# A change to a kernel

A Trainium2 kernel in raw Bass. Each change is traced through the code before it is run; then its result is given, and at the end why.

## The kernel

This version passes the check below. Parts that the changes do not touch are left out, as marked.

~~~python
from contextlib import ExitStack
from math import comb
import concourse.bass as bass
from concourse import mybir
from concourse.alu_op_type import AluOpType as ALU
ACT = mybir.ActivationFunctionType
AX = mybir.AxisListType
F32 = mybir.dt.float32
F32R = mybir.dt.float32r
P = 128
STEPS = 8
DT = 1.0 / STEPS
# ... lines 13 to 15 left out
SPLIT = 3
PAIR = 2
class Split:
    def __init__(self, hi, lo):
        self.hi, self.lo = hi, lo
# ... lines 21 to 24 left out
def as_f32(ap):
    return ap.bitcast(F32)
def split_matmul(pe, out, w, x, start, stop, shared=False):
    pe.matmul(out, w.hi, x.hi, start=start, stop=False, skip_group_check=shared)
    pe.matmul(out, w.hi, x.lo, start=False, stop=False, skip_group_check=shared)
    return pe.matmul(out, w.lo, x.hi, start=False, stop=stop, skip_group_check=shared)
def wait_some(eng, sem, value):
    if not isinstance(value, int) or value > 0:
        eng.wait_ge(sem, value)
def apart(eng, passed):
    eng.sem_inc(passed)
def build(nc, x, adj, alpha, w, d, fc_w, fc_b, l1_w, l1_blin, l1_b, w1, b1, g1, be1, w2, b2, g2, be2,
          wg0, bg0, wg1, bg1, wih, whh, bih, bhh, out):
    B, N, D = x.shape
    KT = N // P
# ... lines 40 to 44 left out
    x_rows = x.rearrange("b (k p) d -> b p k d", p=P)
    out_rows = out.rearrange("b (k p) d -> b p k d", p=P)
    top = ExitStack()
    with top:
        def sb(ctx, name, shape, dt=F32):
            return ctx.enter_context(nc.sbuf_tensor(name, shape, dt))[:]
        def sb_split(ctx, name, shape):
            return Split(sb(ctx, name + "_hi", shape, F32R), sb(ctx, name + "_lo", shape, F32R))
        def sem(name):
            return top.enter_context(nc.semaphore(name))
        bank_a = [top.enter_context(nc.psum_tensor(f"bank_a{i}", [P, 512], F32))[:] for i in range(4)]
        bank_b = [top.enter_context(nc.psum_tensor(f"bank_b{i}", [P, 512], F32))[:] for i in range(4)]
        X = sb(top, "X", [P, KT, B, D])
        ident = sb(top, "ident", [P, P])
        pow_half = sb(top, "pow_half", [P, 8])
        passed = sem("passed")
        adj_rows = sb(top, "adj_rows", [P, KT, N])
        phase_a(nc, sb, sb_split, sem, passed, bank_a, bank_b, X, ident, pow_half, adj_rows, x_rows, adj,
# ... lines 63 to 66 left out
        phase_b(nc, sb, sb_split, sem, passed, bank_a, bank_b, X, ident, pow_half, adj_rows, at, Y2, bn2,
                w1, b1, g1, be1, w2, b2, g2, be2, B, N, D, KT, PAIRS, HID)
        phase_c(nc, sb, sb_split, sem, passed, bank_a, bank_b, X, ident, pow_half, at, Y2, bn2,
                wg0, bg0, wg1, bg1, wih, whh, bih, bhh, out_rows, B, N, D, KT, PAIRS, SKIP, GATES)
class Norm:
    def __init__(self, sb, ctx, sem, passed, name, rows, KT):
        self.passed = passed
        self.stats = sb(ctx, name + "_stats", [P, PAIR * KT, 6])
        self.mv = sb(ctx, name + "_mv", [P, PAIR * KT, 2])
        self.var = sb(ctx, name + "_var", [P, PAIR * KT])
        self.neg_mean = sb(ctx, name + "_neg_mean", [P, PAIR * KT])
        self.rstd = sb(ctx, name + "_rstd", [P, PAIR * KT])
        self.shift = sb(ctx, name + "_shift", [P, PAIR * KT])
        self.rows = rows
        self.tiles = [(k, b) for k in range(KT) for b in range(PAIR)]
        self.has_stats, self.has_mv, self.has_var = sem(name + "_has_stats"), sem(name + "_has_mv"), sem(name + "_has_var")
        self.has_rstd, self.has_shift, self.has_rows = sem(name + "_has_rstd"), sem(name + "_has_shift"), sem(name + "_has_rows")
    def tile(self, X, pair, k, b):
        return X[:, k, bass.ds(pair * PAIR + b, 1), :].rearrange("p a d -> p (a d)")
    def statistics(self, dve, X, pair, n):
        apart(dve, self.passed)
        for t, (k, b) in enumerate(self.tiles):
            last = dve.bn_stats(self.stats[:, t, :], self.tile(X, pair, k, b))
        last.then_inc(self.has_stats, 1)
        dve.wait_ge(self.has_stats, n + 1)
        apart(dve, self.passed)
        for t in range(len(self.tiles)):
            last = dve.bn_aggr(self.mv[:, t, :], self.stats[:, t, :])
        last.then_inc(self.has_mv, 1)
        dve.wait_ge(self.has_mv, n + 1)
        dve.tensor_scalar(self.neg_mean[:, :], self.mv[:, :, 0], -1.0, None, ALU.mult)
        dve.tensor_scalar(self.var[:, :], self.mv[:, :, 1], LN_EPS, None, ALU.add).then_inc(self.has_var, 1)
    def scales(self, pool, pow_half, n):
        pool.wait_ge(self.has_var, n + 1)
        pool.tensor_tensor(self.rstd[:, :], self.var[:, :], pow_half[:, :], ALU.pow).then_inc(self.has_rstd, 1)
        pool.wait_ge(self.has_rstd, n + 1)
        pool.tensor_tensor(self.shift[:, :], self.neg_mean[:, :], self.rstd[:, :], ALU.mult).then_inc(self.has_shift, 1)
    def normalise(self, act, X, pair, n):
        act.wait_ge(self.has_shift, n + 1)
        for t, (k, b) in enumerate(self.tiles):
            last = act.activation(self.rows[:, k, b, :], self.tile(X, pair, k, b), ACT.Identity,
                                  bias=self.shift[:, t:t + 1], scale=self.rstd[:, t:t + 1])
        last.then_inc(self.has_rows, 1)
    def normalise_dve(self, dve, X, pair, n):
        dve.wait_ge(self.has_shift, n + 1)
        for t, (k, b) in enumerate(self.tiles):
            last = dve.tensor_scalar(self.rows[:, k, b, :], self.tile(X, pair, k, b),
                                     self.rstd[:, t:t + 1], self.shift[:, t:t + 1], ALU.mult, ALU.add)
        last.then_inc(self.has_rows, 1)
def phase_a(nc, sb, sb_split, sem, passed, bank_a, bank_b, X, ident, pow_half, adj_rows, x_rows, adj,
            alpha, w, d, fc_w, fc_b, l1_w, l1_blin, l1_b, B, N, D, KT, PAIRS):
    ctx = ExitStack()
    with ctx:
        m_t = [None] + [sb_split(ctx, f"m{i}_t", [P, KT, N]) for i in (1, 2, 3)]
        R = sb_split(ctx, "R", [P, STEPS + 1, D])
        g_bias = sb(ctx, "g_bias", [P, SPLIT, N])
# ... lines 123 to 129 stand in the diff
            l1_raw = sb(tmp, "l1_raw", [P, D])
            d_col = sb(tmp, "d_col", [P, 1])
            fcb_col = sb(tmp, "fcb_col", [P, 1])
            alpha_col = sb(tmp, "alpha_col", [P, KT])
            gain = sb(tmp, "gain", [P, KT])
            keep = sb(tmp, "keep", [P, KT])
# ... lines 136 to 138 left out
            powers = sb(tmp, "powers", [P, STEPS + 1, 2 * D + 1])
            r_sum = sb(tmp, "r_sum", [P, STEPS + 1, D])
            r_bias = sb(tmp, "r_bias", [P, STEPS + 1])
            m_rows = sb(tmp, "m_rows", [P, KT, N])
            m_split = sb_split(tmp, "m_split", [P, KT, N])
            ones = sb(tmp, "ones", [P, P], F32R)
            ones_f = sb(tmp, "ones_f", [P, P])
            has_ident, has_exp = sem("has_ident"), sem("has_exp")
            has_m_rows, m_rows_hi = sem("has_m_rows"), sem("m_rows_hi")
            has_m_split = sem("has_m_split")
            has_ones = sem("has_ones")
            v_filled, v_drained = sem("v_filled"), sem("v_drained")
            m_filled, m_hi, m_drained = sem("m_filled"), sem("m_hi"), sem("m_drained")
            u_filled, link_s, r_hi = sem("u_filled"), sem("setup_link"), sem("r_hi")
# ... lines 153 to 159 stand in the diff
                with nc.allow_non_contiguous_dma(reason="parameter columns"):
                    sp.dma_start(w_raw[:, :], w).then_inc(small_in, 16)
                    sp.dma_start(d_col[:, :], d.rearrange("(p a) -> p a", a=1)).then_inc(small_in, 16)
                    sp.dma_start(alpha_col[:, :], alpha.rearrange("(k p) -> p k", p=P)).then_inc(small_in, 16)
                    sp.dma_start(adj_rows[:, :, :], adj.rearrange("(k p) n -> p k n", p=P)).then_inc(adj_in, 16)
                    sp.dma_start(fc_raw[:, :], fc_w).then_inc(small_in, 16)
                    sp.dma_start(fcb_col[:, :], fc_b.rearrange("(p a) -> p a", a=1)).then_inc(small_in, 16)
# ... lines 167 to 173 stand in the diff
            def _(pool):
                pool.memset(pow_half[:, :], -0.5)
                pool.memset(ident[:, :], 0.0).then_inc(has_ident, 1)
# ... lines 177 to 182 stand in the diff
                act.activation(gain[:, :], alpha_col[:, :], ACT.Exp, scale=-1.0).then_inc(has_exp, 1)
                act.activation(w_l1.hi[:, :], l1_raw[:, :], ACT.Copy).then_inc(w_hi, 1)
                for k in range(KT):
                    act.wait_ge(has_m_rows, k + 1)
                    act.activation(m_split.hi[:, k, :], m_rows[:, k, :], ACT.Copy).then_inc(m_rows_hi, 1)
# ... lines 188 to 195 stand in the diff
                pe.wait_ge(has_ident, 2)
                pe.transpose(bank_b[2][:, 0:D], w_raw[:, :], ident[:, :]).then_inc(v_filled, 1)
                pe.wait_ge(v_drained, 1)
                pe.matmul(bank_b[3][:, 0:D], wd_t[:, :], w_t[:, :], start=True, stop=True).then_inc(v_filled, 1)
                def v_round(i):
                    pe.wait_ge(v_drained, i + 2)
                    v_i = ident[:, :] if i == 0 else powers[:, i - 1, 0:D]
                    bank = bank_b[i % 2]
                    pe.matmul(bank[:, 0:D], v1[:, :], v_i, start=True, stop=True)
                    pe.matmul(bank[:, D:2 * D], fc_raw[:, :], v_i, start=True, stop=True)
# ... lines 206 to 211 stand in the diff
                        for nt in range(KT):
                            last = pe.transpose(bank_a[f % 4][:, nt * P:(nt + 1) * P],
                                                m_rows[:, nt, mt * P:(mt + 1) * P], ident[:, :])
                    else:
                        pe.wait_ge(m_drained, KT * (power - 1))
# ... lines 217 to 222 stand in the diff
                for f in range(KT):
# ... lines 224 to 239 stand in the diff
                def link(ins):
                    done[0] += 1
                    ins.then_inc(link_s, 1)
                    dve.wait_ge(link_s, done[0])
                link(dve.memset(ones_f[:, :], 1.0))
                dve.tensor_copy(ones[:, :], ones_f[:, :]).then_inc(has_ones, 1)
                dve.wait_ge(small_in, 8 * 16)
                link(dve.tensor_scalar(d_col[:, :], d_col[:, :], 0.0, 1.0, ALU.max, ALU.min))
                dve.wait_ge(has_exp, 1)
                link(dve.tensor_scalar(gain[:, :], gain[:, :], 1.0, None, ALU.add))
                link(dve.reciprocal(gain[:, :], gain[:, :]))
                link(dve.tensor_scalar(gain[:, :], gain[:, :], 0.5 * DT, None, ALU.mult))
                link(dve.tensor_scalar(keep[:, :], gain[:, :], -1.0, 1.0 - DT, ALU.mult, ALU.add))
                dve.wait_ge(v_filled, 1)
                dve.tensor_copy(w_t[:, :], bank_b[2][:, 0:D])
                dve.tensor_scalar(wd_t[:, :], bank_b[2][:, 0:D], d_col[:, 0:1], None, ALU.mult).then_inc(v_drained, 1)
                dve.wait_ge(adj_in, 16)
                dve.wait_ge(has_ident, 2)
                for k in range(KT):
                    link(dve.tensor_scalar(m_rows[:, k, :], adj_rows[:, k, :], gain[:, k:k + 1], None, ALU.mult))
                    blk = m_rows[:, k, k * P:(k + 1) * P]
# ... lines 261 to 266 stand in the diff
                last.then_inc(has_m_split, 1)
                def v_drain(i):
                    dve.wait_ge(v_filled, i + 3)
                    dve.tensor_copy(powers[:, i, :], bank_b[i % 2][:, 0:2 * D + 1]).then_inc(v_drained, 1)
                def m_drain(f):
# ... lines 272 to 313 stand in the diff
        hn_t = sb_split(ctx, "hn_t", [P, PAIR, N])
        h_t = sb_split(ctx, "h_t", [P, PAIR, N])
        scores = sb(ctx, "scores", [P, KT, N])
        h_full = scores
        probs = sb(ctx, "probs", [P, KT, N])
        probs_t = sb_split(ctx, "probs_t", [P, KT, N])
        out_t = sb(ctx, "out_t", [P, N])
        neg_max = sb(ctx, "neg_max", [P, PAIR, KT])
# ... lines 322 to 330 stand in the diff
        has_inv, o_filled, o_drained = sem("has_inv"), sem("out_filled"), sem("out_drained")
        A, A_BANKS, A_SPLITS = 18, 3, 10
        C, C_BANKS, C_SPLITS = 24, 4, 14
        banks_0, banks_1, bank_out = bank_a[:3], [bank_a[3]] + bank_b[:3], bank_b[3]
        SCORES, PROBS, OUT = (6, 14), (10, 19), (18, 23)
        def power_of(f):
            return (0, f) if f < 2 else ((f - 2) % 2 + 1, (f - 2) // 2)
        with nc.Block() as block:
            @block.tensor
            def _(pe):
                def a_slot(i, f):
                    pe.wait_ge(a_drained, A * i + f + 1)
# ... lines 343 to 346 left out
                def transpose_tiles(bank, tiles):
                    for k, tile in enumerate(tiles):
                        last = pe.transpose(bank[:, k * P:(k + 1) * P], tile, ident[:, :])
                    return last
                def x0_transposes(i):
                    pe.wait_ge(ln0.has_rows, i + 1)
                    for b in range(PAIR):
                        transpose_tiles(a_slot(i, b), [rows[:, k, b, :] for k in range(KT)]).then_inc(a_filled, 1)
                def m_powers(i, b):
                    pe.wait_ge(x0_lo, i + 1)
                    for q in (1, 2):
                        bank = a_slot(i, 2 + 2 * b + q - 1)
                        for k in range(KT):
                            last = split_matmul(pe, bank[:, :], x0[:, k, b, :], m_t[q][:, k, :], k == 0, k == KT - 1)
                        last.then_inc(a_filled, 1)
                def g_term(i, j):
                    stage = SPLIT - 1 - j
                    for b in range(PAIR):
                        f = 6 + 4 * stage + b
                        bank = a_slot(i, f)
                        if stage == 0:
                            pe.wait_ge(a_drained, A * i + 3 + 2 * b + A_BANKS + 1)
# ... lines 369 to 371 left out
                        if stage:
                            pe.wait_ge(a_drained, A * i + f - 2 + A_BANKS + 1)
                            for k in range(KT):
                                last = split_matmul(pe, bank[:, :], g_rows[:, b, k, :], m_t[3][:, k, :], False, k == KT - 1)
                        last.then_inc(a_filled, 1)
                def g_transposes(i, j):
                    for b in range(PAIR):
                        f = 8 + 4 * (SPLIT - 1 - j) + b
                        bank = a_slot(i, f)
                        pe.wait_ge(a_drained, A * i + f - 2 + A_BANKS + 1)
                        transpose_tiles(bank, [g_full[:, b, k * P:(k + 1) * P] for k in range(KT)]).then_inc(a_filled, 1)
                def in_transposes(j):
                    pe.wait_ge(ln1.has_rows, j + 1)
                    for b in range(PAIR):
                        transpose_tiles(c_slot(j, b), [rows[:, k, b, :] for k in range(KT)]).then_inc(b_filled, 1)
                def project(j):
                    for b in range(PAIR):
                        bank = c_slot(j, 2 + b)
                        pe.wait_ge(b_drained, C * j + b + C_BANKS + 1)
                        split_matmul(pe, bank[:, :], w_l1, hn_t[:, b, :], True, True).then_inc(b_filled, 1)
# ... lines 392 to 401 left out
                def probs_transposes(j, b):
                    pe.wait_ge(has_probs, 2 * KT * j + KT * b + KT)
                    for kt in range(KT):
                        transpose_tiles(c_slot(j, PROBS[b] + kt),
                                        [probs[:, nt, kt * P:(kt + 1) * P] for nt in range(KT)]).then_inc(b_filled, 1)
                def attend(j, b):
                    bank = c_slot(j, OUT[b])
                    for kt in range(KT):
                        pe.wait_ge(b_drained, C * j + PROBS[b] + kt + C_BANKS + 1)
# ... lines 411 to 451 left out
                    if one:
                        attend(j, 1)
                        out_transposes(j, 1)
                turn(0, True, False)
                with pe.Fori(1, PAIRS) as i:
                    turn(i, True, True)
# ... lines 458 to 467 stand in the diff
                def power_round(i, f):
                    q, b = power_of(f)
                    a_round(i, f, f, x_t.hi[:, q, b, :], ACT.Relu if q == 0 else ACT.Copy)
                def g_round(i, j):
                    for b in range(PAIR):
                        a_round(i, 8 + 4 * (SPLIT - 1 - j) + b, 0, g_rows.hi[:, b, :, :].rearrange("p k d -> p (k d)"))
                def c_round(j, f, dst, func=ACT.Copy):
# ... lines 475 to 487 left out
                def round_probs(j, b):
                    for kt in range(KT):
                        c_round(j, PROBS[b] + kt, probs_t.hi[:, kt, :])
                def turn(i, zero, one, ahead):
# ... lines 492 to 495 left out
                    if one:
                        if zero:
                            act.wait_ge(x0_lo, i + 1)
                        ln1.normalise(act, X, j, j)
# ... lines 500 to 502 left out
                    if one:
                        for b in range(PAIR):
                            c_round(j, b, hn_t.hi[:, b, :], ACT.Relu)
# ... lines 506 to 508 left out
                    if one:
                        project(j)
                        for b in range(PAIR):
                            c_round(j, 4 + b, hn_t.hi[:, b, :])
                    if zero:
                        g_round(i, 2)
                    if one:
# ... lines 516 to 522 stand in the diff
                        g_round(i, 1)
# ... lines 524 to 531 stand in the diff
                turn(PAIRS - 1, True, True, False)
                turn(PAIRS, False, True, False)
            @block.gpsimd
            def _(pool):
                def add_b(j):
                    pool.wait_ge(ln1.has_rows, j + 1)
                    for b in range(PAIR):
                        xs = X[:, :, bass.ds(PAIR * j + b, 1), :].rearrange("p k a d -> p k (a d)")
                        last = pool.tensor_tensor(xs, xs, b_row[:, :].unsqueeze(1).to_broadcast([P, KT, D]), ALU.add)
                    last.then_inc(has_xb, 1)
                def turn(i, one, ahead):
                    if one:
                        ln1.scales(pool, pow_half, i - 1)
# ... lines 545 to 551 stand in the diff
                turn(PAIRS - 1, True, False)
# ... lines 553 to 563 stand in the diff
                    bank = banks_0[f % A_BANKS]
                    if q == 0:
                        ins = dve.scalar_tensor_tensor(x_t.lo[:, q, b, :], bank[:, :], 0.0, as_f32(x_t.hi[:, q, b, :]),
                                                       ALU.max, ALU.subtract)
                    else:
                        ins = dve.tensor_tensor(x_t.lo[:, q, b, :], bank[:, :], as_f32(x_t.hi[:, q, b, :]), ALU.subtract)
                    ins.then_inc(a_drained, 1)
                def g_full_of(i, j):
                    for b in range(PAIR):
                        f = 6 + 4 * (SPLIT - 1 - j) + b
                        dve.wait_ge(a_filled, A * i + f + 1)
                        dve.tensor_tensor(g_full[:, b, :], banks_0[f % A_BANKS][:, :], g_bias[:, j, :], ALU.add).then_inc(a_drained, 1)
                def g_rest(i, j):
                    stage = SPLIT - 1 - j
                    for b in range(PAIR):
                        f = 8 + 4 * stage + b
                        dve.wait_ge(a_hi, A_SPLITS * i + 6 + 2 * stage + b + 1)
                        flat = "p k d -> p (k d)"
                        dve.tensor_tensor(g_rows.lo[:, b, :, :].rearrange(flat), banks_0[f % A_BANKS][:, :],
                                          as_f32(g_rows.hi[:, b, :, :]).rearrange(flat), ALU.subtract).then_inc(a_drained, 1)
                def residual(i):
                    for b in range(PAIR):
                        dve.wait_ge(a_filled, A * i + 16 + b + 1)
                        xs = X[:, :, bass.ds(PAIR * i + b, 1), :].rearrange("p k a d -> p k (a d)")
                        dve.tensor_tensor(xs, banks_0[(16 + b) % A_BANKS][:, :].rearrange("p (k d) -> p k d", k=KT), xs,
                                          ALU.add).then_inc(a_drained, 1)
                def c_rest(j, f, n, hi, lo, relu=False):
                    dve.wait_ge(b_hi, C_SPLITS * j + n + 1)
                    bank = banks_1[f % C_BANKS]
                    if relu:
                        ins = dve.scalar_tensor_tensor(lo, bank[:, :], 0.0, as_f32(hi), ALU.max, ALU.subtract)
                    else:
                        ins = dve.tensor_tensor(lo, bank[:, :], as_f32(hi), ALU.subtract)
                    ins.then_inc(b_drained, 1)
                def edges(j, b, nt):
# ... lines 599 to 601 left out
                    dve.tensor_tensor(scores[:, nt, :], banks_1[(SCORES[b] + nt) % C_BANKS][:, :], adj_rows[:, nt, :],
                                      ALU.mult).then_inc(b_drained, 1)
                def mask(j, b, nt):
                    dve.wait_ge(b_drained, C * j + SCORES[b] + nt + C_BANKS + 1)
                    dve.tensor_scalar(probs[:, nt, :], scores[:, nt, :], 0.0, MASKED, ALU.is_equal, ALU.mult).then_inc(has_mask, 1)
                def maximum(j, b, nt):
                    dve.wait_ge(has_mask, 2 * KT * j + KT * b + nt + 1)
                    apart(dve, passed)
                    dve.tensor_tensor_reduce(scores[:, nt, :], scores[:, nt, :], probs[:, nt, :], -1.0, 3.0e38,
                                             ALU.add, ALU.min, neg_max[:, b, nt:nt + 1]).then_inc(has_neg, 1)
# ... lines 612 to 637 left out
                def turn(i, zero, one, ahead):
                    j = i - 1
                    if one:
                        dve.wait_ge(a_drained, A * i + A_BANKS)
                        ln1.statistics(dve, X, j, j)
# ... lines 643 to 651 left out
                    if one:
                        for b in range(PAIR):
                            dve.wait_ge(b_hi, C_SPLITS * j + 2 + b + 1)
                            dve.scalar_tensor_tensor(h_t.lo[:, b, :], banks_1[2 + b][:, :], blin_col[:, 0:1],
                                                     as_f32(h_t.hi[:, b, :]), ALU.add, ALU.subtract).then_inc(b_drained, 1)
# ... lines 657 to 663 left out
                    if ahead:
                        ln0.statistics(dve, X, i + 1, i + 1)
# ... lines 666 to 668 left out
                        g_full_of(i, 1)
                    if one:
                        rest_of_probs(j, 0)
                    if zero:
                        g_rest(i, 1)
                    if one:
# ... lines 675 to 681 stand in the diff
                        attention_rows(j, 0)
                        rest_of_probs(j, 1)
                    if zero:
                        residual(i)
                    if one:
                        attention(j, 1)
                        attention_rows(j, 1)
                for _ in range(A_BANKS):
                    dve.engine_nop().then_inc(a_drained, 1)
# ... lines 691 to 699 stand in the diff
                turn(PAIRS - 1, True, True, False)
                turn(PAIRS, False, True, False)
def phase_b(nc, sb, sb_split, sem, passed, bank_a, bank_b, X, ident, pow_half, adj_rows, at, Y2, bn2,
            w1, b1, g1, be1, w2, b2, g2, be2, B, N, D, KT, PAIRS, HID):
    ctx = ExitStack()
    with ctx:
        Y1 = sb(ctx, "Y1", [P, HID, B, N])
        ah_t = sb_split(ctx, "ah_t", [P, KT, N])
        w1_t = sb_split(ctx, "w1_t", [P, HID * P])
        w2_t = sb_split(ctx, "w2_t", [P, HID, D])
# ... lines 710 to 714 left out
        stats1 = sb(ctx, "stats1", [P, HID, B, 6])
        stats2 = sb(ctx, "stats2", [P, B, 6])
# ... lines 717 to 719 left out
        with ExitStack() as tmp:
# ... lines 721 to 732 left out
            with nc.Block() as block:
                @block.sync
                def _(sp):
                    with nc.allow_non_contiguous_dma(reason="parameter columns"):
                        sp.dma_start(w1_raw[:, :, :], w1.rearrange("(a p) d -> p a d", p=P)).then_inc(params_in, 16)
                        sp.dma_start(w2_raw[:, :], w2).then_inc(params_in, 16)
                        for dst, src in ((b1_col, b1), (g1_col, g1), (be1_col, be1)):
                            sp.dma_start(dst[:, :], src.rearrange("(a p) -> p a", p=P)).then_inc(params_in, 16)
                        for n, src in enumerate((b2, g2, be2)):
                            sp.dma_start(out_cols[:, n:n + 1], src.rearrange("(p a) -> p a", a=1)).then_inc(params_in, 16)
                @block.gpsimd
                def _(pool):
                    pool.wait_ge(has_deg, 1)
                    pool.tensor_tensor(dinv[:, :], deg[:, :], pow_half[:, 0:KT], ALU.pow).then_inc(has_dinv, 1)
# ... lines 747 to 768 left out
                def _(act):
                    banks = bank_a + bank_b
                    for f in range(4):
                        act.wait_ge(s_filled, f + 1)
                        act.activation(at.hi[:, f, :], banks[f][:, :], ACT.Copy).then_inc(s_hi, 1)
                    act.wait_ge(s_filled, 5)
                    act.activation(w1_t.hi[:, :], banks[4][:, 0:HID * P], ACT.Copy).then_inc(s_hi, 1)
                    act.wait_ge(s_filled, 6)
                    act.activation(w2_t.hi[:, :, :].rearrange("p a d -> p (a d)"), banks[5][:, 0:HID * P], ACT.Copy).then_inc(s_hi, 1)
                    for f in range(6, 10):
                        act.wait_ge(s_filled, f + 1)
                        act.activation(ah_t.hi[:, f - 6, :], banks[f % 8][:, :], ACT.Copy, scale=dinv[:, f - 6:f - 5]).then_inc(s_hi, 1)
                @block.vector
                def _(dve):
                    banks = bank_a + bank_b
                    done = [0]
                    def link(ins):
                        done[0] += 1
                        ins.then_inc(link_s, 1)
                        dve.wait_ge(link_s, done[0])
# ... lines 789 to 792 left out
                    for f in range(4):
                        dve.wait_ge(s_hi, f + 1)
                        dve.tensor_reduce(cols_sum[:, f:f + 1], banks[f][:, :], AX.X, ALU.add)
                        dve.tensor_tensor(at.lo[:, f, :], banks[f][:, :], as_f32(at.hi[:, f, :]), ALU.subtract).then_inc(s_drained, 1)
                    dve.wait_ge(s_drained, 4)
                    link(dve.scalar_tensor_tensor(deg[:, :], rows_sum[:, :], 1.0, cols_sum[:, :], ALU.add, ALU.add))
                    dve.tensor_tensor(deg[:, :], deg[:, :], diag[:, :], ALU.subtract).then_inc(has_deg, 1)
                    for f, part, bank in ((4, w1_t, banks[4]), (5, w2_t.view("p a d -> p (a d)"), banks[5])):
                        dve.wait_ge(s_hi, f + 1)
                        dve.tensor_tensor(part.lo[:, :], bank[:, 0:HID * P], as_f32(part.hi[:, :]), ALU.subtract).then_inc(s_drained, 1)
# ... lines 803 to 808 left out
                    for k in range(KT):
                        dve.tensor_scalar(loops[:, k, :], loops[:, k, :], dinv[:, k:k + 1], None, ALU.mult).then_inc(has_loops, 1)
                    for f in range(6, 10):
                        dve.wait_ge(s_hi, f + 1)
                        dve.scalar_tensor_tensor(ah_t.lo[:, f - 6, :], banks[f % 8][:, :], dinv[:, f - 6:f - 5],
                                                 as_f32(ah_t.hi[:, f - 6, :]), ALU.mult, ALU.subtract).then_inc(s_drained, 1)
        with ExitStack() as tmp:
            rows = sb(tmp, "rows2", [P, KT, PAIR, D])
            f_in = sb_split(tmp, "f_in", [P, 2, KT, PAIR, D])
            agg_t = sb_split(tmp, "agg_t", [P, PAIR, N])
            ln2 = Norm(sb, tmp, sem, passed, "ln2", rows, KT)
# ... lines 820 to 824 left out
            def columns(dve, turn, first, mvs, stats, scale_shift, gamma, beta, n):
# ... lines 826 to 829 left out
                dve.tensor_scalar(bn_var[:, first:first + n], mvs[:, :, 1], BN_EPS, None, ALU.add).then_inc(has_bvar, 1)
                dve.wait_ge(has_brstd, turn)
                dve.tensor_tensor(scale_shift[:, :, 0], gamma, bn_rstd[:, first:first + n], ALU.mult).then_inc(bn_link, 1)
                dve.wait_ge(bn_link, 2 * turn - 1)
                dve.tensor_tensor(scale_shift[:, :, 1], mvs[:, :, 0], scale_shift[:, :, 0], ALU.mult).then_inc(bn_link, 1)
                dve.wait_ge(bn_link, 2 * turn)
                dve.tensor_tensor(scale_shift[:, :, 1], beta, scale_shift[:, :, 1], ALU.subtract).then_inc(has_bn, 1)
            with nc.Block() as block:
# ... lines 838 to 863 left out
                def _(act):
                    def split_f(i, s):
                        wait_some(act, f_lo, i)
                        ln2.normalise(act, X, i, i)
                        act.wait_ge(ln2.has_rows, i + 1)
                        act.activation(f_in.hi[:, s, :, :, :], rows[:, :, :, :], ACT.Relu).then_inc(f_hi, 1)
                    def turn(i, s, ahead):
                        for b in range(PAIR):
                            act.wait_ge(agg_filled, PAIR * i + b + 1)
                            act.activation(agg_t.hi[:, b, :], bank_a[PAIR * s + b][:, :], ACT.Copy).then_inc(agg_hi, 1)
# ... lines 874 to 889 left out
                def _(pool):
# ... lines 891 to 893 left out
                    pool.tensor_tensor(bn_rstd[:, 0:HID], bn_var[:, 0:HID], pow_half[:, 0:HID], ALU.pow).then_inc(has_brstd, 1)
                @block.vector
                def _(dve):
                    def split_f(i, s):
                        dve.wait_ge(f_hi, i + 1)
                        flat = "p k b d -> p (k b d)"
                        dve.scalar_tensor_tensor(f_in.lo[:, s, :, :, :].rearrange(flat), rows[:, :, :, :].rearrange(flat), 0.0,
                                                 as_f32(f_in.hi[:, s, :, :, :]).rearrange(flat), ALU.max, ALU.subtract).then_inc(f_lo, 1)
                    def turn(i, s, ahead, further):
                        for b in range(PAIR):
                            dve.wait_ge(agg_hi, PAIR * i + b + 1)
                            dve.tensor_tensor(agg_t.lo[:, b, :], bank_a[PAIR * s + b][:, :], as_f32(agg_t.hi[:, b, :]),
                                              ALU.subtract).then_inc(agg_drained, 1)
# ... lines 907 to 929 left out
        with ExitStack() as tmp:
# ... lines 931 to 938 left out
            with nc.Block() as block:
# ... lines 940 to 954 left out
                def _(act):
                    def norm(j):
                        for a in range(HID):
                            act.activation(hidden(j, a), hidden(j, a), ACT.Relu, bias=bn1[:, a, 1:2], scale=bn1[:, a, 0:1]).then_inc(has_z, 1)
# ... lines 959 to 974 left out
                def _(pool):
                    with pool.Fori(0, B // RING) as t:
                        for s in range(RING):
                            j = RING * t + s
                            pool.wait_ge(z_hi_1, j + 1)
                            pool.tensor_tensor(z.lo[:, s, 1, :], hidden(j, 1), as_f32(z.hi[:, s, 1, :]), ALU.subtract).then_inc(z_lo_1, 1)
                    pool.wait_ge(has_bvar, 2)
                    pool.tensor_tensor(bn_rstd[:, 2:3], bn_var[:, 2:3], pow_half[:, 0:1], ALU.pow).then_inc(has_brstd, 1)
                @block.vector
                def _(dve):
                    def split_z(j, s):
# ... lines 986 to 993 left out
                        dve.tensor_tensor(z.lo[:, s, 0, :], hidden(j, 0), as_f32(z.hi[:, s, 0, :]), ALU.subtract).then_inc(z_lo_0, 1)
# ... lines 995 to 1010 left out
                    dve.wait_ge(y_stats, Y * PAIRS + B)
                    columns(dve, 2, 2, mv[:, 2:3, :], [stats2[:, :, :].rearrange("p b s -> p (b s)")],
                            bn2[:, :].unsqueeze(1), out_cols[:, 1:2], out_cols[:, 2:3], 1)
def phase_c(nc, sb, sb_split, sem, passed, bank_a, bank_b, X, ident, pow_half, at, Y2, bn2,
# ... lines 1015 to 1020 left out
    before = [sum(len(gates_of(u[1])) for u in UNITS[:n]) for n in range(len(UNITS) + 1)]
# ... lines 1022 to 1027 left out
    with wrapped as ctx:
# ... lines 1029 to 1035 left out
        with ExitStack() as tmp:
# ... lines 1037 to 1047 left out
            with nc.Block() as block:
                @block.sync
                def _(sp):
                    with nc.allow_non_contiguous_dma(reason="parameter columns"):
                        sp.dma_start(raw[:, 0:SKIP, :, :], wih.rearrange("l (g p) h -> p l g h", p=P)).then_inc(params_in, 16)
                        sp.dma_start(raw[:, SKIP:2 * SKIP - 1, :, :],
                                     whh[1:SKIP].rearrange("l (g p) h -> p l g h", p=P)).then_inc(params_in, 16)
                        sp.dma_start(wg_raw[:, 0, :], wg0).then_inc(params_in, 16)
                        sp.dma_start(wg_raw[:, 1, :], wg1).then_inc(params_in, 16)
                        sp.dma_start(bg_raw[:, 0, :], bg0.partition_broadcast(P)).then_inc(params_in, 16)
                        sp.dma_start(bg_raw[:, 1, :], bg1.partition_broadcast(P)).then_inc(params_in, 16)
                        for l in range(SKIP):
                            sp.dma_start(bih_col[:, l, :], bih[l].rearrange("(g p) -> p g", p=P)).then_inc(params_in, 16)
                            sp.dma_start(bhh_col[:, l, :], bhh[l].rearrange("(g p) -> p g", p=P)).then_inc(params_in, 16)
# ... lines 1062 to 1081 left out
                def _(act):
# ... lines 1083 to 1088 left out
                    act.activation(wg.hi[:, :, :], wg_raw[:, :, :], ACT.Copy).then_inc(small_hi, 1)
# ... lines 1090 to 1114 left out
                self.rows = sb(ctx, n + "rows", [P, PAIR, KT, D])
# ... lines 1116 to 1127 left out
                self.hi = sem(n + "hi")
# ... lines 1129 to 1164 left out
        with nc.Block() as block:
# ... lines 1166 to 1333 left out
            def _(dve):
                def pair_of(s, u):
                    return STREAMS * u + s.number
                def split_input(s, u):
                    dve.wait_ge(s.f_hi, u + 1)
                    flat = "p b k d -> p (b k d)"
# ... lines 1340 to 1472 left out
~~~

## The check

Each version is built for the chip and then run in the instruction-level simulator with its race detector on. The run must end, and the outputs must be finite and agree with the reference within bounds. A version can fail by a data race, a semaphore race, a deadlock, NaN or inf, wrong values, a read of memory that it has not written, or a refusal by the build. The simulator fills memory that was never written with NaN and refuses most reads of bytes that still belong to an earlier tile.

## Change 1, to the kernel above

~~~diff
--- before.py
+++ after.py
@@ -123,7 +123,19 @@
         w_l1 = sb_split(ctx, "w_l1", [P, D])
         blin_col = sb(ctx, "blin_col", [P, 1])
         b_row = sb(ctx, "b_row", [P, D])
-        x_in, adj_in, small_in = sem("x_in"), sem("adj_in"), sem("small_in")
+        rows = sb(ctx, "rows", [P, KT, PAIR, D])
+        x0 = sb_split(ctx, "x0", [P, KT, PAIR, D])
+        ln0 = Norm(sb, ctx, sem, passed, "ln0", rows, KT)
+        x_in, x_first_in, adj_in, small_in = sem("x_in"), sem("x_first_in"), sem("adj_in"), sem("small_in")
+        x0_hi, x0_lo = sem("x0_hi"), sem("x0_lo")
+        def round_x0(act, i):
+            act.wait_ge(ln0.has_rows, i + 1)
+            act.activation(x0.hi[:, :, :, :], rows[:, :, :, :], ACT.Relu).then_inc(x0_hi, 1)
+        def rest_of_x0(dve, i):
+            dve.wait_ge(x0_hi, i + 1)
+            flat = "p k b d -> p (k b d)"
+            dve.scalar_tensor_tensor(x0.lo[:, :, :, :].rearrange(flat), rows[:, :, :, :].rearrange(flat), 0.0,
+                                     as_f32(x0.hi[:, :, :, :]).rearrange(flat), ALU.max, ALU.subtract).then_inc(x0_lo, 1)
         with ExitStack() as tmp:
             w_raw = sb(tmp, "w_raw", [P, D])
             fc_raw = sb(tmp, "fc_raw", [P, D])
@@ -153,7 +165,7 @@
             r_full, w_hi = sem("r_full"), sem("w_l1_hi")
             def v_rounds(f):
                 i = 2 * (f - KT) + 1
-                return [r for r in (i, i + 1) if r <= STEPS]
+                return [r for r in (i, i + 1) if 1 <= r <= STEPS]
             block = tmp.enter_context(nc.Block())
             @block.sync
             def _(sp):
@@ -167,7 +179,9 @@
                     sp.dma_start(l1_raw[:, :], l1_w).then_inc(small_in, 16)
                     sp.dma_start(blin_col[:, :], l1_blin.rearrange("(p a) -> p a", a=1)).then_inc(small_in, 16)
                     sp.dma_start(b_row[:, :], l1_b.partition_broadcast(P)).then_inc(small_in, 16)
-                with sp.Fori(0, B) as b:
+                for b in range(PAIR):
+                    sp.dma_start(X[:, :, b, :], x_rows[b]).then_inc(x_first_in, 16)
+                with sp.Fori(PAIR, B) as b:
                     sp.dma_start(X[:, :, bass.ds(b, 1), :].rearrange("p k a d -> p k (a d)"),
                                  x_rows[bass.ds(b, 1)].rearrange("a p k d -> p k (a d)")).then_inc(x_in, 16)
             @block.gpsimd
@@ -177,6 +191,7 @@
                 pool.wait_ge(has_ident, 1)
                 pool.affine_select(out=ident[:, :], in_=ident[:, :], compare_op=ALU.not_equal, fill=1.0,
                                    base=0, pattern=[[-1, P]], channel_multiplier=1).then_inc(has_ident, 1)
+                ln0.scales(pool, pow_half, 0)
             @block.scalar
             def _(act):
                 act.wait_ge(small_in, 8 * 16)
@@ -188,8 +203,13 @@
                 for f in range(3 * KT):
                     act.wait_ge(m_filled, f + 1)
                     act.activation(m_t[f // KT + 1].hi[:, f % KT, :], bank_a[f % 4][:, :], ACT.Copy).then_inc(m_hi, 1)
-                act.wait_ge(r_full, 1)
-                act.activation(R.hi[:, :, :], r_sum[:, :, :], ACT.Copy).then_inc(r_hi, 1)
+                    if f == KT:
+                        ln0.normalise(act, X, 0, 0)
+                    if f == KT + 1:
+                        round_x0(act, 0)
+                    if f == 2 * KT:
+                        act.wait_ge(r_full, 1)
+                        act.activation(R.hi[:, :, :], r_sum[:, :, :], ACT.Copy).then_inc(r_hi, 1)
             @block.tensor
             def _(pe):
                 pe.wait_ge(small_in, 8 * 16)
@@ -206,6 +226,9 @@
                     pe.matmul(bank[:, 2 * D:2 * D + 1], v_i, fcb_col[:, :], start=True, stop=True).then_inc(v_filled, 1)
                 def m_fill(f):
                     power, mt = f // KT + 1, f % KT
+                    rounds = v_rounds(f)
+                    for i in rounds[:1]:
+                        v_round(i)
                     if f >= 4:
                         pe.wait_ge(m_drained, f - 3)
                     if power == 1:
@@ -217,6 +240,9 @@
                         for kt in range(KT):
                             last = split_matmul(pe, bank_a[f % 4][:, :], m_split[:, kt, mt * P:(mt + 1) * P],
                                                 m_t[power - 1][:, kt, :], kt == 0, kt == KT - 1)
+                            if kt == 1:
+                                for i in rounds[1:]:
+                                    v_round(i)
                     last.then_inc(m_filled, 1)
                 pe.wait_ge(has_m_rows, KT)
                 v_round(0)
@@ -224,16 +250,15 @@
                     m_fill(f)
                 pe.wait_ge(has_m_split, 1)
                 for f in range(KT, 3 * KT):
-                    for i in v_rounds(f):
-                        v_round(i)
                     m_fill(f)
-                pe.wait_ge(has_ones, 1)
-                for q in (1, 2):
-                    for n, part in enumerate((m_t[q].hi, m_t[q].lo)):
-                        for kt in range(KT):
-                            last = pe.matmul(bank_b[q + 1][:, :], ones[:, :], part[:, kt, :],
-                                             start=(n == 0 and kt == 0), stop=(n == 1 and kt == KT - 1))
-                last.then_inc(u_filled, 1)
+                    if f == 2 * KT:
+                        pe.wait_ge(has_ones, 1)
+                        for q in (1, 2):
+                            for n, part in enumerate((m_t[q].hi, m_t[q].lo)):
+                                for kt in range(KT):
+                                    last = pe.matmul(bank_b[q + 1][:, :], ones[:, :], part[:, kt, :],
+                                                     start=(n == 0 and kt == 0), stop=(n == 1 and kt == KT - 1))
+                        last.then_inc(u_filled, 1)
             @block.vector
             def _(dve):
                 done = [0]
@@ -261,6 +286,7 @@
                     dve.scalar_tensor_tensor(blk, ident[:, :], keep[:, k:k + 1], blk, ALU.mult, ALU.add).then_inc(has_m_rows, 1)
                 dve.wait_ge(v_filled, 2)
                 dve.tensor_scalar(v1[:, :], bank_b[3][:, 0:D], DT, None, ALU.mult).then_inc(v_drained, 1)
+                dve.tensor_tensor(w_l1.lo[:, :], l1_raw[:, :], as_f32(w_l1.hi[:, :]), ALU.subtract)
                 for k in range(KT):
                     dve.wait_ge(m_rows_hi, k + 1)
                     last = dve.tensor_tensor(m_split.lo[:, k, :], m_rows[:, k, :], as_f32(m_split.hi[:, k, :]), ALU.subtract)
@@ -272,42 +298,53 @@
                     dve.wait_ge(m_hi, f + 1)
                     dve.tensor_tensor(m_t[f // KT + 1].lo[:, f % KT, :], bank_a[f % 4][:, :],
                                       as_f32(m_t[f // KT + 1].hi[:, f % KT, :]), ALU.subtract).then_inc(m_drained, 1)
+                def add_power(i):
+                    dve.wait_ge(v_drained, i + 3)
+                    k = STEPS - i
+                    c = float(comb(STEPS, k))
+                    dve.tensor_scalar(r_bias[:, k:k + 1], powers[:, i, 2 * D:2 * D + 1], c, None, ALU.mult)
+                    v_i = ident[:, :] if i == 0 else powers[:, i - 1, 0:D]
+                    f_v = powers[:, i, D:2 * D]
+                    if i == 0:
+                        link(dve.tensor_scalar(r_sum[:, k, :], f_v, c, None, ALU.mult))
+                        for k in range(STEPS):
+                            last = dve.tensor_scalar(r_sum[:, k, :], v_i, DT, None, ALU.mult)
+                    else:
+                        last = dve.scalar_tensor_tensor(r_sum[:, k, :], f_v, c, r_sum[:, k, :], ALU.mult, ALU.add)
+                        for k in range(STEPS - i):
+                            last = dve.scalar_tensor_tensor(r_sum[:, k, :], v_i, DT * comb(k + i, k), r_sum[:, k, :],
+                                                            ALU.mult, ALU.add)
+                    link(last)
                 v_drain(0)
                 for f in range(KT):
                     m_drain(f)
+                dve.wait_ge(x_first_in, 16 * PAIR)
+                ln0.statistics(dve, X, 0, 0)
+                add_power(0)
                 for f in range(KT, 3 * KT):
                     for i in v_rounds(f):
                         v_drain(i)
                     m_drain(f)
+                    for i in v_rounds(f):
+                        add_power(i)
+                    if f == KT + 2:
+                        rest_of_x0(dve, 0)
                     if f == 2 * KT - 1:
-                        dve.wait_ge(v_drained, STEPS + 3)
-                        for k in range(STEPS + 1):
-                            c = float(comb(STEPS, k))
-                            dve.tensor_scalar(r_bias[:, k:k + 1], powers[:, STEPS - k, 2 * D:2 * D + 1], c, None, ALU.mult)
-                            last = dve.tensor_scalar(r_sum[:, k, :], powers[:, STEPS - k, D:2 * D], c, None, ALU.mult)
-                        for i in range(STEPS):
-                            link(last)
-                            v_i = ident[:, :] if i == 0 else powers[:, i - 1, 0:D]
-                            for k in range(STEPS - i):
-                                last = dve.scalar_tensor_tensor(r_sum[:, k, :], v_i, DT * comb(k + i, k), r_sum[:, k, :],
-                                                                ALU.mult, ALU.add)
-                        last.then_inc(r_full, 1)
-                dve.wait_ge(u_filled, 1)
-                for j in range(SPLIT):
-                    k = SPLIT * j
-                    last = dve.tensor_scalar(g_bias[:, j, :], bank_b[2][:, :], r_bias[:, k + 1:k + 2], r_bias[:, k:k + 1],
-                                             ALU.mult, ALU.add)
-                link(last)
-                for j in range(SPLIT):
-                    k = SPLIT * j
-                    dve.scalar_tensor_tensor(g_bias[:, j, :], bank_b[3][:, :], r_bias[:, k + 2:k + 3], g_bias[:, j, :],
-                                             ALU.mult, ALU.add)
-                dve.wait_ge(w_hi, 1)
-                dve.tensor_tensor(w_l1.lo[:, :], l1_raw[:, :], as_f32(w_l1.hi[:, :]), ALU.subtract)
-                dve.wait_ge(r_hi, 1)
-                dve.tensor_tensor(R.lo[:, :, :], r_sum[:, :, :], as_f32(R.hi[:, :, :]), ALU.subtract)
-        rows = sb(ctx, "rows", [P, KT, PAIR, D])
-        x0 = sb_split(ctx, "x0", [P, KT, PAIR, D])
+                        dve.engine_nop().then_inc(r_full, 1)
+                    if f == 2 * KT:
+                        dve.wait_ge(u_filled, 1)
+                        for j in range(SPLIT):
+                            k = SPLIT * j
+                            last = dve.tensor_scalar(g_bias[:, j, :], bank_b[2][:, :], r_bias[:, k + 1:k + 2], r_bias[:, k:k + 1],
+                                                     ALU.mult, ALU.add)
+                        link(last)
+                        for j in range(SPLIT):
+                            k = SPLIT * j
+                            dve.scalar_tensor_tensor(g_bias[:, j, :], bank_b[3][:, :], r_bias[:, k + 2:k + 3], g_bias[:, j, :],
+                                                     ALU.mult, ALU.add)
+                    if f == 2 * KT + 1:
+                        dve.wait_ge(r_hi, 1)
+                        dve.tensor_tensor(R.lo[:, :, :], r_sum[:, :, :], as_f32(R.hi[:, :, :]), ALU.subtract)
         x_t = sb_split(ctx, "x_t", [P, SPLIT, PAIR, N])
         g_full = sb(ctx, "g_full", [P, PAIR, N])
         g_rows = sb_split(ctx, "g_rows", [P, PAIR, KT, D])
@@ -322,9 +359,7 @@
         row_sum = sb(ctx, "row_sum", [P, PAIR, KT])
         inv_sum = sb(ctx, "inv_sum", [P, PAIR, KT])
         h_rows = hn_t.view("p b (k d) -> p b k d", k=KT)
-        ln0 = Norm(sb, ctx, sem, passed, "ln0", rows, KT)
         ln1 = Norm(sb, ctx, sem, passed, "ln1", rows, KT)
-        x0_hi, x0_lo = sem("x0_hi"), sem("x0_lo")
         a_filled, a_hi, a_drained = sem("a_filled"), sem("a_hi"), sem("a_drained")
         b_filled, b_hi, b_drained, b_full = sem("b_filled"), sem("b_hi"), sem("b_drained"), sem("b_full")
         has_xb, has_neg, has_mask, has_probs = sem("has_xb"), sem("has_neg"), sem("has_mask"), sem("has_probs")
@@ -458,10 +493,6 @@
                 turn(PAIRS, False, True)
             @block.scalar
             def _(act):
-                def split_x0(i):
-                    act.wait_ge(ln0.has_rows, i + 1)
-                    wait_some(act, a_filled, A * (i - 1) + 6)
-                    act.activation(x0.hi[:, :, :, :], rows[:, :, :, :], ACT.Relu).then_inc(x0_hi, 1)
                 def a_round(i, f, n, dst, func=ACT.Copy):
                     act.wait_ge(a_filled, A * i + f + 1)
                     act.activation(dst, banks_0[f % A_BANKS][:, :], func).then_inc(a_hi, 1)
@@ -516,7 +547,8 @@
                         exponentials(j, 0)
                     if ahead:
                         ln0.normalise(act, X, i + 1, i + 1)
-                        split_x0(i + 1)
+                        act.wait_ge(a_filled, A * i + 6)
+                        round_x0(act, i + 1)
                     if one:
                         round_probs(j, 0)
                     if zero:
@@ -524,8 +556,6 @@
                     if one:
                         exponentials(j, 1)
                         round_probs(j, 1)
-                ln0.normalise(act, X, 0, 0)
-                split_x0(0)
                 turn(0, True, False, True)
                 with act.Fori(1, PAIRS - 1) as i:
                     turn(i, True, True, True)
@@ -545,7 +575,6 @@
                         add_b(i - 1)
                     if ahead:
                         ln0.scales(pool, pow_half, i + 1)
-                ln0.scales(pool, pow_half, 0)
                 turn(0, False, True)
                 with pool.Fori(1, PAIRS - 1) as i:
                     turn(i, True, True)
@@ -553,11 +582,6 @@
                 turn(PAIRS, True, False)
             @block.vector
             def _(dve):
-                def split_x0(i):
-                    dve.wait_ge(x0_hi, i + 1)
-                    flat = "p k b d -> p (k b d)"
-                    dve.scalar_tensor_tensor(x0.lo[:, :, :, :].rearrange(flat), rows[:, :, :, :].rearrange(flat), 0.0,
-                                             as_f32(x0.hi[:, :, :, :]).rearrange(flat), ALU.max, ALU.subtract).then_inc(x0_lo, 1)
                 def power_rest(i, f):
                     dve.wait_ge(a_hi, A_SPLITS * i + f + 1)
                     q, b = power_of(f)
@@ -675,7 +699,7 @@
                         softmax(j, 1)
                         attention(j, 0)
                     if ahead:
-                        split_x0(i + 1)
+                        rest_of_x0(dve, i + 1)
                     if zero:
                         g_full_of(i, 0)
                     if one:
@@ -691,9 +715,7 @@
                 for _ in range(C_BANKS):
                     dve.engine_nop().then_inc(b_drained, 1)
                 dve.engine_nop().then_inc(o_drained, 1)
-                dve.wait_ge(x_in, 16 * B)
-                ln0.statistics(dve, X, 0, 0)
-                split_x0(0)
+                dve.wait_ge(x_in, 16 * (B - PAIR))
                 turn(0, True, False, True)
                 with dve.Fori(1, PAIRS - 1) as i:
                     turn(i, True, True, True)
~~~

### Trace

Step 1. The hunks, in order.
- Allocation: `rows`, `x0`, `ln0`, `x0_hi`, `x0_lo` move above `tmp`. New semaphore `x_first_in`; helpers `round_x0` and `rest_of_x0`.
- `v_rounds` gains `1 <= r`.
- SP: two loads on `x_first_in`, the rest on `x_in` from `PAIR`.
- Pool: `ln0.scales(pool, pow_half, 0)` moves into setup.
- ACT: `ln0.normalise`, `round_x0` and the `R.hi` copy move inside the `f` loop.
- PE: `v_round` calls move into `m_fill`; the column sums (banks `bank_b[2]`, `bank_b[3]`) move to `f == 2 * KT`.
- DVE: the `w_l1.lo` subtraction moves up to just after `v1`; `add_power` replaces the bulk `r_sum` loop; `g_bias` and `R.lo` move into the loop; statistics of pair 0 enter setup.
- Main block: the first-pair work goes, `x_in` is awaited for `16 * (B - PAIR)`, and `split_x0` is renamed.

Step 2. Sizes. `X` is rearranged into `KT` row blocks, and the bank `[P, 512]` holds `KT` blocks of 128, so KT = 4 and D = 128. `rows` takes 4*2*128*4 = 4096 bytes, `x0` 8192. These now coexist with the `tmp` buffers; B is not printed, so no total can be formed.

Step 3. SP and `x_first_in`. Two loads give 32, and DVE waits `16 * PAIR` = 32, the full count of both. The Fori gives 16*(B-2), and the main block waits exactly that. Does anyone read a later pair earlier? Setup uses pair 0 only. That count agrees.

Step 4. `v_rounds` and PE. For f = 0 to 3, i runs from -7 to -1, and the filter leaves nothing (f = 3 would have given 0). f = 4 gives 1, 2; f = 7 gives 7, 8; f = 8 gives 9, dropped. `v_round(1)` waits `v_drained` 3: `w_t`/`wd_t` 1, `v1` 2, `v_drain(0)` 3. `v_round(2)`, inside the `kt` loop, waits 4, from `v_drain(1)`, which needs `v_filled` 4, already issued. DVE reaches it before `m_drain(4)`, so no cycle. Is the open group in `bank_a` disturbed? `v_round` writes `bank_b[0]` or `bank_b[1]`. The Trainium skill's PSUM page says `first_mm` clears only its own bank by quadrants, so the partial sum survives.

Step 5. Column sums at f = 8. `m_fill(8)` has power 3 and waits `m_drained` 8, so both halves of `m_t[1]` and `m_t[2]` are written. `bank_b[2]` held `w_raw` transposed and was drained at `v_drained` 1; `bank_b[3]` at 2. DVE waits `u_filled` after `m_drain(8)`, which needs only `m_hi` 9. PE's later `m_fill(f)` needs drains up to f - 3: f = 11 needs 8 and f = 9, 10 less. No deadlock.

Step 6. ACT at f = 4: `ln0.normalise` waits `has_shift` 1, from Pool after `has_var` 1, from DVE statistics placed before DVE's f = 4. ACT issued `m_hi` 5 first, and DVE's statistics need only the first four drains. At f = 5, `round_x0` waits `has_rows` 1. DVE's `rest_of_x0` after f = 6 waits `x0_hi` 1. At f = 8 ACT waits `r_full`, which DVE gives after f = 7, needing `m_hi` 8, already sent. `R.hi` then feeds `r_hi`, awaited after f = 9, and DVE's f = 9 drain needs `m_hi` 10, which comes after `R.hi`. The chain ends.

Step 7. Pool: `pow_half` is written by memset ahead of the `ident` memset, whose increment is awaited by `pool.wait_ge(has_ident, 1)`. The `pow` then reads `pow_half` on the same partitions. That wait covers the earlier memset of `pow_half` too, so these bytes are written before they are read.

Step 8. `add_power`. i = 0: `r_sum[8]` = c*f_v, linked; `r_sum[0..7]` = DT * ident, comb(k, k) being 1; linked. i = 3: k = 5 adds comb(8,5)*f_v, then `r_sum[0..4]` gain DT*comb(k+3,k)*v_3. Within i = 3 the two writes hit distinct k. i = 8: k = 0 adds f_v, and the inner range is empty. Every row gets one f_v and its v_i terms, as in the removed code. `powers[:, i]` is covered by `v_drained` i + 3. `r_full` on `engine_nop` follows `link(last)`, so the sums have landed.

Step 9. The `w_l1.lo` move. New place: `dve.tensor_tensor(w_l1.lo[:, :], l1_raw[:, :], as_f32(w_l1.hi[:, :]), ALU.subtract)`. The removed pair began with `dve.wait_ge(w_hi, 1)`, and that wait appears nowhere in the added lines. The writer is ACT: `act.activation(w_l1.hi[:, :], l1_raw[:, :], ACT.Copy).then_inc(w_hi, 1)`. Does any earlier DVE wait cover it?
- `small_in` covers `l1_raw` only.
- `has_exp` 1 is incremented by the activation before the `w_l1.hi` copy, so it says nothing of the copy.
- `v_filled` 1 and 2 come from PE, whose printed waits there are `small_in`, `has_ident` and `v_drained`; none comes from ACT.
- `adj_in` and `has_ident` come from SP and Pool.
- `link_s` is DVE's own.
- `m_rows_hi`, the first later ACT increment (after `w_l1.hi` in ACT's queue), is awaited in the loop directly below, one instruction too late.

So the ACT write and the DVE read of `w_l1.hi` have no order. The Trainium skill's architecture page says the engines run in parallel and synchronise only through semaphores.

Step 10. Would values or NaN show before that? ACT's copy is likely to finish early, since DVE does several linked operations first, so the numbers would probably be right. The missing edge exists on every schedule.

Step 11. Main block. ACT keeps `act.wait_ge(a_filled, A * i + 6)` before `round_x0(act, i + 1)`; for pair 0 the old wait was non-positive. `rest_of_x0(dve, i + 1)` keeps its `x0_hi` wait. `ln0.scales` for n = 0 runs once, in setup. Nothing else is opened.

Step 12. One fault stands: the read of `w_l1.hi` at the moved subtraction, whose wait on `w_hi` went with the removed block. The race detector should report it as an unordered write on ACT and read on DVE. A read of memory that it has not written is a lesser possibility, only if the copy ran late.

Verdict before the run: it fails with a data race (chance of passing: 4 in 100).

### Result

The version failed with a data race.

~~~text
RaceCondition: Single-core race (core 0)
READ(w_l1_hi) without proper synchronization with prior op WRITE(w_l1_hi) which is Activation instruction #2, but this READ is only synchronized with Activation instructions through #1.
Prior Instruction I-97 : ACT Activation out=[dt.float32r@w_l1_hi_set:[[128, 128], [1, 128]]] in=[dt.float32@l1_raw_set:[[128, 128], [1, 128]], 0, 1, 0] func=ActivationFunctionType.Copy  update:S[w_l1_hi]++1
Current Instruction I-369 : DVE TensorTensor out=[dt.float32r@w_l1_lo_set:[[128, 128], [1, 128]]] in=[dt.float32@l1_raw_set:[[128, 128], [1, 128]], dt.float32@w_l1_hi_set:[[128, 128], [1, 128]]] op=AluOpType.subtract 
~~~

## Trying a fix

Step 9 found this fault. The message's WRITE, Activation instruction #2 (I-97), is the ACT copy that increments w_hi. Its READ (I-369) is the moved DVE subtraction, ordered only through #1, the has_exp activation. The lost wait on w_hi must precede that subtraction.

~~~diff
--- before.py
+++ after.py
@@ -287,4 +287,5 @@
                 dve.wait_ge(v_filled, 2)
                 dve.tensor_scalar(v1[:, :], bank_b[3][:, 0:D], DT, None, ALU.mult).then_inc(v_drained, 1)
+                dve.wait_ge(w_hi, 1)
                 dve.tensor_tensor(w_l1.lo[:, :], l1_raw[:, :], as_f32(w_l1.hi[:, :]), ALU.subtract)
                 for k in range(KT):
~~~

The increment sits on the ACT copy itself, so a count of 1 orders the DVE read after the write. ACT reaches that copy after waiting only for small_in, so the new wait cannot close a cycle. No count or allocation changes. Other moved reads keep their waits, among them r_full, r_hi, x0_hi and u_filled. What remains is a second fault that the first one hid, in the left-out lines or the reordered setup; that seems unlikely. Chance of passing: 88 in 100.

The patched version passed the check.

The pass confirms that `dve.wait_ge(w_hi, 1)` closes the reported race and that nothing else stops this check; the patched version was not run on a chip. It cures the fault and keeps the change. "Must" is too strong in the cause: the subtraction could also stand after the `m_rows_hi` loop. The wait gives up only the chance that the subtraction starts before ACT's copy ends.

## Why change 1 failed

The deciding rule is the Trainium skill's architecture page, which states that engines synchronise only through semaphores and that unsynchronised access to the same memory is a real hazard. Before the change, the wait on `w_hi` directly before the subtraction gave that order. On a chip a stale `w_l1.hi` could therefore be read; whether the copy usually lands first is not run.

The trace in hindsight. Step 9 decided it.

Step 5 is false at "f = 9, 10 less": for power 3 `m_fill` also runs `pe.wait_ge(m_drained, KT * (power - 1))`, which is 8, so f = 8 to 11 all need at least 8. The conclusion of no deadlock is unaffected, since those 8 drains precede f = 8 on DVE.

Step 10's guess that the numbers would probably be right is not run. The pass of the patched version, which differs by the one wait, settles for the check the doubts over space, deadlock and the other moved work in steps 2 to 8 and 11.

To carry over. When an instruction is moved up an engine's stream, list the waits that stood before it, and check that a wait before the new place covers the writer of each operand, not merely an earlier instruction of the same engine.
